# A change to a kernel

A Trainium2 kernel in raw Bass. Each change is traced through the code before it is run; then its result is given, and at the end why.

## The inputs

The reference program's inputs, by name, type and shape:

~~~text
x: float32 [12500, 256]
src: int32 [200000]
dst: int32 [200000]
L0_gnn_eps: float32 [1]
L0_gnn_W1: float32 [256, 512]
L0_gnn_b1: float32 [512]
L0_gnn_W2: float32 [512, 256]
L0_gnn_b2: float32 [256]
L0_gnn_gamma: float32 [256]
L0_gnn_beta: float32 [256]
L0_ffn_gate_w: float32 [256, 8]
L0_ffn_gate_b: float32 [8]
L0_ffn_w1: float32 [8, 256, 1024]
L0_ffn_b1: float32 [8, 1024]
L0_ffn_w2: float32 [8, 1024, 256]
L0_ffn_b2: float32 [8, 256]
~~~

## The kernel

This version passes the check below. Parts that the changes do not touch are left out, as marked.

~~~python
import math
from contextlib import ExitStack
from dataclasses import dataclass
import numpy as np
import concourse.bass as bass
from concourse import mybir
ALU = mybir.AluOpType
ACT = mybir.ActivationFunctionType
AX = mybir.AxisListType
RMAX = bass.bass_isa.ReduceOp.max
F32 = mybir.dt.float32
F16 = mybir.dt.float16
I32 = mybir.dt.int32
P = 128
N = 12500
D = 256
NE = 200000
NX = 8
F = 1024
CAP = -(-5 * N // (4 * NX))
# ... lines 21 to 24 left out
QT = 4
QN = QT * P
NQ = -(-N // QN)
NB = NQ * QT
# ... lines 29 to 37 left out
FIRST = tuple(sum(sum(tiles) for tiles in UNIT_TILES[:u]) for u in range(NU + 1))
HT = FIRST[NU]
# ... lines 40 to 49 left out
NG = -(-(ET - HT) // GT)
# ... lines 51 to 60 left out
SLOTS = QN * -(-CAP // QN)
SG = SLOTS // QN
ROW = D + 12
R5 = 5
# ... lines 65 to 67 left out
assert NQ % R5 == 0 and D == 2 * P and PAD_DST >= N
assert EP % PT == 0 and HT % PT == 0 and HI * P >= N and KEY <= 2 * D
MIX = 4
PIECES = 2
TILES, MIXED = {}, {}
# ... lines 73 to 85 left out
ORDER = sorted(AT, key=lambda q: AT[q]) + [NQ - 1]
assert sorted(ORDER) == list(range(NQ)) and PIECES * RG * MIX * XK == HI - HI % XK
# ... lines 88 to 98 left out
def walk(engine, stages, count, ring):
    def step(s):
        for stage, lag in stages:
            if 0 <= s - lag < count:
                stage(s - lag, (s - lag) % ring, (s - lag) // ring)
    for s in range(ring):
        step(s)
    with engine.Fori(1, count // ring - 1) as it:
        for j in range(ring):
            for stage, lag in stages:
                stage(it * ring + j - lag, (j - lag) % ring, it if j >= lag else it - 1)
    for s in range(count - ring, count + max(lag for _, lag in stages)):
        step(s)
def wait_count(engine, sem, value, register, step=1):
    if isinstance(value, int):
        engine.wait_ge(sem, value)
    else:
        engine.wait_ge(sem, register)
        engine.reg_add(register, register, step)
def counter(engine, name, start):
    register = engine.alloc_register(name)
    engine.reg_mov(register, start)
    return register
def at(q, n=1):
    return bass.ds(q * n, n)
def kernel_program(nc, x, src, dst, src_tail, dst_tail, eps, W1, b1, W2, b2, gamma, beta, gate_w, gate_b,
                   w1, xb1, w2, xb2, out):
    table = nc.dram_tensor("table", (P, NB, 2 * D), F16, kind="Internal").ap()
    rows_of = nc.dram_tensor("rows_of", (P, EP), I32, kind="Internal").ap()
    targets = nc.dram_tensor("targets", (P, EP), I32, kind="Internal").ap()
    buf = nc.dram_tensor("slot_rows", (NX * SLOTS, ROW), F32, kind="Internal").ap()
    with ExitStack() as whole:
# ... lines 131 to 137 left out
        halves = Halves(keep("halves", [P, 4, 2, DK * F], F16), keep("b1_two", [P, 2, FC], F32),
                        keep("tile_words", [1, NX // 2], I32))
        with ExitStack() as gnn:
            def hold(name, shape, dt):
                return gnn.enter_context(nc.sbuf_tensor(name, shape, dt))
            nodes = hold("nodes", [P, NQ, QT * D], F32)
            stats = hold("stats", [P, DK, NQ * 6], F32)
            gam = hold("gam", [P, DK], F32)
            bet = hold("bet", [P, DK], F32)
            with ExitStack() as edges:
                def lend(name, shape, dt):
                    return edges.enter_context(nc.sbuf_tensor(name, shape, dt))
                words, cols = halves.lend(I32, NG), halves.lend(I32, HG)
                plan = Plan(
                    cold=lend("cold", [P, NG * GT], F32), key=lend("key", [P, HT], F32), low=lend("low", [P, HT], F32),
                    words=words, cols=cols,
                    unit=lend("unit", [P, NU], I32), least=lend("least", [P, NG], F32),
                    above=lend("above", [P, NG], F32), below=lend("below", [P, NG], F32),
                    upper=lend("upper", [P, NU], F32), lower=lend("lower", [P, NU], F32),
                    general=lend("general", [P, 1], I32), base=lend("base", [P, NB], F32),
# ... lines 158 to 163 left out
                with ExitStack() as signals:
                    norm = stage_norm(nc, signals, x, src, dst, src_tail, dst_tail, eps, b1, b2, gamma, beta, table,
# ... lines 166 to 168 left out
                    stage_edges(nc, norm, halves, table, rows_of, targets, buf, ident, nodes, plan, stats, w1f, w2f, W1, W2, W1s,
# ... lines 170 to 223 left out
def stage_norm(nc, signals, x, src, dst, src_tail, dst_tail, eps, b1, b2, gamma, beta, table, rows_of, targets,
               ident, epsc, nodes, plan, halves, w1f, w2f, W1s, W2s, b1s, b2s, gam, bet):
    with ExitStack() as ctx:
        def sb(name, shape, dt):
            return ctx.enter_context(nc.sbuf_tensor(name, shape, dt))
        def sem(name):
            return signals.enter_context(nc.semaphore(name))
        xin = flat32(plan.counts).bitcast(F32)[:, 0:R5 * QT * D].rearrange("p (r t d) -> p r t d", r=R5, t=QT)
        src_all = flat32(w1f).bitcast(I32)[:, 0:EP]
        dsti = flat32(w2f).bitcast(I32)[:, 0:EP]
        ranges_of = flat32(w1f).bitcast(I32)[:, EP:EP + NP]
# ... lines 235 to 240 left out
        row_no = halves.lend(I32, EP)
# ... lines 242 to 247 left out
        block = rest[:, HT:HT + 2 * NP].bitcast(I32).rearrange("p (a n) -> p a n", a=2)
        block8 = rest[:, HT + 2 * NP:HT + 2 * NP + 2 * NG].rearrange("p (a n) -> p a n", a=2)
        hot_min = flat32(W2s)[:, 0:HT]
        bound = flat32(W2s)[:, HT:HT + NG]
        gmin = flat32(W1s)[:, 0:HG]
        gmini = flat32(W1s).bitcast(I32)[:, HG:2 * HG]
        spans = flat32(W1s)[:, 2 * HG:2 * HG + NG]
        spani = flat32(W1s).bitcast(I32)[:, 2 * HG + NG:2 * HG + 2 * NG]
        blocki = flat32(W2s).bitcast(I32)[:, HT + NG:HT + 3 * NG].rearrange("p (a g) -> p a g", a=2)
# ... lines 257 to 264 left out
        turnf = sb("n_turnf", [P, NU], I32)
# ... lines 266 to 275 left out
        def norm_sync(sp):
            def load(q, j, rnd):
                if not (isinstance(rnd, int) and rnd == 0):
                    sp.wait_ge(s_xn, q - R5 + 1)
                if isinstance(q, int) and q == NQ - 1:
                    sp.dma_start(xin[:, j, 0, :], x[q * QN:q * QN + P, :]).then_inc(s_x[j], 16)
                    sp.dma_start(xin[0:N - q * QN - P, j, 1, :], x[q * QN + P:N, :]).then_inc(s_x[j], 16)
# ... lines 283 to 289 left out
            for q in range(2):
                load(q, q, 0)
# ... lines 292 to 296 left out
            for q in range(2, R5):
                load(q, q, 0)
            for it in range(1, NQ // R5 - 1):
                for j in range(R5):
                    store(it * R5 + j - R5, j, it - 1)
                    load(it * R5 + j, j, it)
# ... lines 303 to 306 left out
            for q in range(NQ - R5, NQ):
                store(q - R5, q % R5, q // R5 - 1)
                load(q, q % R5, q // R5)
            for q in range(NQ - R5, NQ):
                store(q, q % R5, q // R5)
            for j in range(R5):
                sp.wait_ge(s_tab[j], 16 * (NQ // R5))
            sp.wait_ge(s_kept, 32)
        def norm_gpsimd(pool):
# ... lines 316 to 320 left out
            for a, b, least in BOUNDS:
                nc.gpsimd.memset(bound[:, a:b], float(least)).then_inc(s_const, 1)
# ... lines 323 to 338 left out
        def norm_scalar(act):
# ... lines 340 to 358 left out
            normed = counter(act, "n_normed", R5)
            walk(act, [(std, 0), (parts, 1)], NQ, R5)
            act.wait_ge(s_w, 64)
        def norm_vector(dve):
# ... lines 363 to 365 left out
            stat_seen = counter(dve, "n_stat_seen", R5 + 1)
# ... lines 367 to 374 left out
            def stat(q, j, rnd):
                if isinstance(q, int) and q == NQ - 1:
# ... lines 377 to 386 left out
            def norm(q, j, rnd):
# ... lines 388 to 398 left out
            def extremes():
# ... lines 400 to 402 left out
                for tiles, a, b in ((ends[:, hot_to], 0, HT // PT), (plan.cold[:, :], HT // PT, NP)):
                    by_four = tiles.rearrange("p (g t) -> p g t", t=PT)
# ... lines 405 to 409 left out
                dve.sem_inc(s_ends, 1)
            def sources():
# ... lines 412 to 419 left out
                dve.sem_inc(s_rows, 1)
                then(nc.vector.scalar_tensor_tensor(out=kone, in0=high, scalar=float(TW), in1=ends[:, hot_to],
                                                    op0=ALU.mult, op1=ALU.add))
            def windows():
# ... lines 424 to 446 left out
                then(nc.vector.tensor_tensor(wrong[3], block8[:, 0, :], bound, ALU.add))
# ... lines 448 to 493 left out
            def columns():
# ... lines 495 to 509 left out
            walk(dve, [(stat, 0), (norm, 1), (low, 2), (ranges, 0)], NQ, R5)
            windows()
            words()
            columns()
            dve.wait_ge(s_rng, link[0])
            dve.sem_inc(s_plan, 1)
        return Norm(norm_sync, norm_gpsimd, norm_scalar, norm_vector, s_tab, s_kept, s_lo, s_self, s_plan, s_id)
def stage_edges(nc, norm, halves, table, rows_of, targets, buf, ident, nodes, plan, stats, w1f, w2f, W1, W2, W1s, W2s, b1s,
                b2s):
    with ExitStack() as ctx:
        def sb(name, shape, dt):
            return ctx.enter_context(nc.sbuf_tensor(name, shape, dt))
        def psum(name, shape, dt):
            return ctx.enter_context(nc.psum_tensor(name, shape, dt))
        def sem(name):
            return ctx.enter_context(nc.semaphore(name))
        OR = 6
        BANKS = 4
        LAST = P * -(-(N - (NQ - 1) * QN) // P)
# ... lines 529 to 534 left out
        ranges_of = flat32(w1f).bitcast(I32)[:, EP:EP + NP]
        counts = plan.counts
        got = halves.lend(F16, RG, GT, 2 * D)
        idx = halves.lend(I32, RG, GT)
# ... lines 539 to 545 left out
        some = sb("e_some", [P, 2, PT], I32)
# ... lines 547 to 549 left out
        product = tally[:, BANKS - 1, :]
# ... lines 551 to 571 left out
        def ring_at(shift):
            return bass.ds(nc.s_assert_within(shift, 0, P - 1, skip_runtime_bounds_check_because="a remainder"), P)
# ... lines 574 to 579 left out
        def tiles_at(n, r):
            tiles = TILES.get(n, ())
            parts = (0, 0, 1, 2) if n in SPREAD or n == 0 else (0, 1, 2, 3)
            return tiles[len(tiles) * parts[r] // parts[RG]:len(tiles) * parts[r + 1] // parts[RG]]
# ... lines 584 to 594 left out
        with nc.Block() as block:
            @block.sync
            def _(sp):
                norm.sync(sp)
                def indices(n, r):
                    first = n * (RG * GT) + (HT + r * GT)
                    sp.dma_start(idx[:, r, :], rows_of[:, bass.ds(first, GT)]).then_inc(s_idx[r], 16)
                for r in range(RG):
                    indices(0, r)
                sp.wait_ge(norm.s_plan, 1)
# ... lines 605 to 630 left out
            def _(pool):
                norm.gpsimd(pool)
                pool.wait_ge(norm.s_kept, 32)
                nc.gpsimd.memset(zero[:, :], 0.0).then_inc(s_zero, 1)
                def gather(r):
                    for t in range(GT):
                        pool.indirect_dma_start(
                            got[:, r, t, :], None, table.rearrange("p h d -> (p h) d"),
                            bass.IndirectOffsetOnAxis(ap=idx[:, r, t:t + 1], axis=0)).then_inc(s_got[r], 16)
# ... lines 640 to 642 left out
                pinned = counter(pool, "pinned", 32)
                pool.wait_ge(norm.s_plan, 1)
                with pool.If(general_rounds(pool) > 0):
                    with pool.Fori(0, general_rounds(pool)):
                        pool.wait_ge(s_pin, pinned)
                        pool.reg_add(pinned, pinned, 32)
                        for t in range(PT):
                            pool.indirect_dma_start(
                                some_rows[:, t, :], None, table.rearrange("p h d -> (p h) d"),
                                bass.IndirectOffsetOnAxis(ap=some[:, 0, t:t + 1], axis=0)).then_inc(s_pgot, 16)
                    pool.wait_ge(s_zero, 1)
                done = counter(pool, "done", 2)
                free = counter(pool, "free", 1)
                have = counter(pool, "have", 32)
                with pool.Fori(0, SINGLE // RG):
                    for r in range(RG):
                        pool.wait_ge(s_idx[r], have)
                        pool.wait_ge(s_sum, done)
                        pool.reg_add(done, done, 1)
                        gather(r)
                    pool.reg_add(have, have, 16)
                with pool.Fori(0, NG // RG - SINGLE // RG - 1):
                    for r in range(RG):
                        pool.wait_ge(s_idx[r], have)
                        pool.wait_ge(s_free, free)
                        pool.reg_add(free, free, 1)
                        gather(r)
                    pool.reg_add(have, have, 16)
# ... lines 671 to 675 left out
            def _(pe):
                turn = counter(pe, "turn", 1)
                pe.sem_inc(s_pfree, 1)
                pe.wait_ge(s_init, 1)
                pe.wait_ge(norm.s_plan, 1)
                pe.wait_ge(norm.s_id, 2)
                with pe.If(general_rounds(pe) > 0):
                    with pe.Fori(0, general_rounds(pe)) as g:
                        first, end_ = block_range(pe, pe.value_load(ranges_of[0:1, at(g)], min_val=0, max_val=1 << 14))
                        pe.wait_ge(s_pgot, g * (16 * PT) + 16 * PT)
                        with pe.Fori(first, end_):
                            pe.wait_ge(s_phot, turn)
                            pe.wait_ge(s_padd, turn)
                            pe.reg_add(turn, turn, 1)
# ... lines 690 to 695 left out
                        pe.wait_ge(s_psum, pe.snap(pe.snap(turn) - 1))
                        pe.sem_inc(s_pfree, 1)
                    pe.reg_mov(turn, 1)
                pe.sem_inc(s_tile, OR)
                pe.sem_inc(s_used, 2)
# ... lines 701 to 712 left out
                def gathered(n, r):
# ... lines 714 to 716 left out
                    pe.reg_add(left, windows, 0)
                    with pe.Fori(0, left):
                        place = pe.snap(turn) % 2
                        pe.wait_ge(s_hot, turn)
                        pe.wait_ge(s_add, turn)
                        pe.reg_add(turn, turn, 1)
# ... lines 723 to 728 left out
                    pe.wait_ge(s_sum, turn)
                    pe.sem_inc(s_free, 1)
# ... lines 731 to 736 left out
                def piece(number):
# ... lines 738 to 741 left out
                    for k in range(width):
                        ins = nc.tensor.matmul(product, counts[:, k0 + k, 0:P], part[:, number % 2, k, :],
# ... lines 744 to 769 left out
                pe.reg_mov(turn, SINGLE + 1)
# ... lines 771 to 783 left out
                quad(NQ - 1, LAST)
            @block.scalar
            def _(act):
                norm.scalar(act)
                act.wait_ge(norm.s_lo, NQ)
                act.wait_ge(norm.s_self, 1)
# ... lines 790 to 813 left out
                act.wait_ge(norm.s_plan, 1)
# ... lines 815 to 823 left out
                quad(NQ - 1, LAST)
            @block.vector
            def _(dve):
                norm.vector(dve)
                turn = counter(dve, "turn", 1)
                last = counter(dve, "last", 0)
                nc.vector.memset(sums[:, :, :], 0.0).then_inc(s_init, 1)
                dve.wait_ge(s_init, 1)
                for q in range(OWN, NQ):
                    nc.vector.tensor_scalar(nodes[:, q, :], nodes[:, q, :], plan.selfs[:, 0:1], None,
                                            ALU.mult).then_inc(s_own2, 1)
                dve.wait_ge(norm.s_kept, 32)
                dve.wait_ge(s_own, OWN)
                dve.wait_ge(s_own2, NQ - OWN)
                def one_hot(rows, number, place, tiles, s_made):
                    nc.vector.tensor_scalar(rel[:, place, 0:tiles], rows, plan.base[:, block_no(number)], None,
                                            ALU.subtract).then_inc(s_made, 1)
                    dve.wait_ge(s_made, turn)
                    for t in range(tiles):
# ... lines 843 to 849 left out
                dve.sem_inc(s_padd, 1)
                with dve.If(general_rounds(dve) > 0):
                    with dve.Fori(0, general_rounds(dve)) as g:
# ... lines 853 to 856 left out
                        with dve.Fori(first, end_) as number:
                            one_hot(somef[:, :], dve.snap(number), 0, PT, s_prel).then_inc(s_phot, 1)
                            dve.wait_ge(s_psum, turn)
                            dve.wait_ge(s_padd, turn)
                            add_sums(0, dve.snap(number)).then_inc(s_padd, 1)
                            dve.reg_add(turn, turn, 1)
                    dve.wait_ge(s_padd, turn)
                    nc.vector.memset(sums[:, 0, 0:D], 0.0).then_inc(s_cleared, 1)
                    dve.wait_ge(s_cleared, 1)
                    dve.reg_mov(turn, 1)
                dve.sem_inc(s_sum, 1)
                dve.sem_inc(s_add, 1)
                dve.reg_mov(turn, SINGLE + 1)
                last_group = counter(dve, "last_group", SINGLE - 1)
# ... lines 871 to 893 left out
                def gathered(n, r):
# ... lines 895 to 898 left out
                    with dve.Fori(0, windows) as window:
                        place = dve.snap(dve.snap(turn) % 2)
# ... lines 901 to 903 left out
                        dve.wait_ge(s_rel, turn)
# ... lines 905 to 908 left out
                        dve.wait_ge(s_sum, turn)
                        dve.wait_ge(s_add, turn)
# ... lines 911 to 913 left out
                        dve.reg_add(turn, turn, 1)
# ... lines 915 to 924 left out
                def count(group):
# ... lines 926 to 930 left out
                    place = counts[:, :, bass.ds(column, TW)]
# ... lines 932 to 948 left out
                def spread(u, turns):
                    first = dve.snap(dve.value_load(plan.unit[0:1, u:u + 1], min_val=0, max_val=N) // P)
# ... lines 951 to 970 left out
                for n in range(NIT):
                    if n in MIXED and MIXED[n][1] == 0:
                        fold(MIXED[n][0])
                    for r in range(RG):
# ... lines 975 to 980 left out
                        if n in SPREAD and r == 0:
                            spread(SPREAD[n], n * RG + 2 if n * RG < SINGLE else turn)
                        for q in quads_at(n, r):
                            quad(q, n * RG + r + 2 if n * RG < SINGLE else turn)
                dve.wait_ge(s_sum, turn)
                dve.wait_ge(s_add, turn)
                then(add_window(dve.snap(dve.snap(dve.snap(turn) + 1) % 2), group_no(dve.snap(last_group))))
                quad(NQ - 1, turn)
                measure(NQ - 1, N - (NQ - 1) * QN)
@dataclass
class Route:
# ... lines 992 to 997 left out
    s_scat: object
# ... lines 999 to 1006 left out
def stage_route(nc, signals, x, gate_w, gate_b, buf, out, ident, epsc, nodes, stats, gam, bet, w1, xb1, w2, w1f, w2f,
                b1f, halves):
    with ExitStack() as ctx:
        def sb(name, shape, dt):
            return ctx.enter_context(nc.sbuf_tensor(name, shape, dt))
        def psum(name, shape, dt):
            return ctx.enter_context(nc.psum_tensor(name, shape, dt))
        def sem(name):
            return signals.enter_context(nc.semaphore(name))
# ... lines 1016 to 1050 left out
        tiles = sb("r_tiles", [1, 2, NX], I32)
        pad = sb("r_pad", [P, NB], F32)
        offset = sb("r_offset", [P, NB], F32)
        slots = sb("r_slots", [P, R5, QT], I32)
# ... lines 1055 to 1064 left out
        s_scat = [sem(f"r_scat{j}") for j in range(R5)]
# ... lines 1066 to 1071 left out
        def route_sync(sp):
# ... lines 1073 to 1075 left out
            def load(q, j, rnd):
                if not (isinstance(rnd, int) and rnd == 0):
                    sp.wait_ge(s_x2, q - R5 + 1)
                if isinstance(q, int) and q == NQ - 1:
                    sp.dma_start(xin[:, j, 0, :], x[q * QN:q * QN + P, :]).then_inc(s_x[j], 16)
                    sp.dma_start(xin[0:N - q * QN - P, j, 1, :], x[q * QN + P:N, :]).then_inc(s_x[j], 16)
# ... lines 1082 to 1084 left out
            def store(q, j, rnd):
                sp.wait_ge(s_x2, q + 1)
                if isinstance(q, int) and q == NQ - 1:
                    sp.dma_start(out[q * QN:q * QN + P, :], row[:, j, 0, 0:D]).then_inc(s_out[j], 16)
                    sp.dma_start(out[q * QN + P:N, :], row[0:N - q * QN - P, j, 1, 0:D]).then_inc(s_out[j], 16)
# ... lines 1090 to 1092 left out
            walk(sp, [(load, 0), (store, 3)], NQ, R5)
            for j in range(R5):
                sp.wait_ge(s_out[j], 16 * (NQ // R5) + (16 if j == (NQ - 1) % R5 else 0))
            for j in range(R5):
                sp.wait_ge(s_scat[j], 16 * QT * (NQ // R5))
        def route_gpsimd(pool):
# ... lines 1099 to 1108 left out
            bound = pool.to_reg(NX * SLOTS - 1)
            def scatter(q, j):
                pool.wait_ge(s_slot, q + 1)
                for t in range(QT):
                    pool.indirect_dma_start(
                        buf, bass.IndirectOffsetOnAxis(ap=slots[:, j, t:t + 1], axis=0), row[:, j, t, :], None,
                        bounds_check=bound, oob_is_err=False).then_inc(s_scat[j], 16)
            pool.wait_ge(s_rows, 1)
            for q in range(NQ):
                scatter(q, q % R5)
        def route_tensor(pe):
            def turn(q, j, rnd):
# ... lines 1121 to 1161 left out
            walk(pe, [(turn, 1), (counts, 4), (gate, 3), (turn_back, 2)], NQ, R5)
            pe.wait_ge(s_slot, NQ)
            nc.tensor.matmul(count[:, 0, :], ones[:, :], seen[:, NQ % R5, :], start=True, stop=True).then_inc(s_count, 1)
        def route_scalar(act):
# ... lines 1166 to 1170 left out
            def norm(q, j, rnd):
# ... lines 1172 to 1189 left out
            def columns(q, j, rnd):
# ... lines 1191 to 1194 left out
            walk(act, [(columns, 3), (rows, 2), (norm, 0), (std, 1)], NQ, R5)
# ... lines 1196 to 1198 left out
        def route_vector(dve):
# ... lines 1200 to 1215 left out
            nc.vector.tensor_scalar(pad[:, :], node1[:, :], float(N), SKIP, ALU.is_gt,
# ... lines 1217 to 1222 left out
            stat_seen = counter(dve, "r_stat_seen", R5)
            def add(q, j, rnd):
                dve.wait_ge(s_turn, q + 1)
                if isinstance(q, int) and q == NQ - 1:
# ... lines 1227 to 1229 left out
                if not (isinstance(rnd, int) and rnd == 0):
                    dve.wait_ge(s_out[j], rnd * 16)
                    dve.wait_ge(s_scat[j], rnd * (16 * QT))
# ... lines 1233 to 1242 left out
            def low_columns(q, j, rnd):
# ... lines 1244 to 1247 left out
            def norm(q, j, rnd):
# ... lines 1249 to 1318 left out
                placed(p, 1)
                placed(p, 2, nc.vector.tensor_reduce(pos[:, :], mine[:, :, :], AX.X, ALU.add))
                placed(p, 2)
                placed(p, 3, nc.vector.scalar_tensor_tensor(out=slot[:, :], in0=best[:, :], scalar=-float(SLOTS),
                                                            in1=pos[:, :], op0=ALU.mult, op1=ALU.add))
                placed(p, 4, nc.vector.tensor_scalar(over[:, :], pos[:, :], float(CAP), SKIP, ALU.is_gt, ALU.mult))
                placed(p, 4)
                placed(p, 5, nc.vector.tensor_tensor(slot2[:, :], slot[:, :], over[:, :], ALU.add))
                placed(p, 6, nc.vector.tensor_scalar(row[:, i, :, D + 2], node1[:, at(p, QT)], 1.0, None, ALU.mult))
                placed(p, 6)
                nc.vector.tensor_tensor(slots[:, i, :], slot2[:, :], offset[:, at(p, QT)],
                                        ALU.add).then_inc(s_slot, 1)
            walk(dve, [(low_columns, 3), (add, 1), (route, 3), (norm, 1)], NQ, R5)
            last_slots(NQ - 1, (NQ - 1) % R5)
            dve.wait_ge(s_count, NQ + 1)
            nc.vector.tensor_scalar(tiles[:, 0, :], count[0:1, 0, :], float(CAP), float(P - 1), ALU.min,
                                    ALU.add).then_inc(s_tiles, 1)
            dve.wait_ge(s_tiles, 1)
            nc.vector.tensor_scalar(tiles[:, 1, :], tiles[:, 0, :], 7, None, ALU.arith_shift_right).then_inc(s_tiles, 1)
# ... lines 1338 to 1343 stand in the diff
                                           in1=halves.w1h[:, 0, :, :], op0=ALU.mult, op1=ALU.subtract)
            nc.vector.scalar_tensor_tensor(out=halves.w2l[:, 0, :, :], in0=w2f[:, :, :], scalar=W_SCALE,
                                           in1=halves.w2h[:, 0, :, :], op0=ALU.mult, op1=ALU.subtract).then_inc(s_split, 1)
        return Route(route_sync, route_gpsimd, route_tensor, route_scalar, route_vector, s_out, s_scat, s_whi, s_split,
                     s_tiles)
def stage_experts(nc, route, buf, w1, xb1, w2, xb2, out, ident, w1f, w2f, b1f, halves):
    with ExitStack() as ctx:
        def sb(name, shape, dt):
            return ctx.enter_context(nc.sbuf_tensor(name, shape, dt))
        def psum(name, shape, dt):
            return ctx.enter_context(nc.psum_tensor(name, shape, dt))
        def sem(name):
            return ctx.enter_context(nc.semaphore(name))
        NS = NX * SG
        R8 = 2 * SG
        RR = 4
        RW = R8
        MB = 4
        GUARD, META = 6, 5
        w1h, w1l, w2h, w2l, b1s, words = halves.w1h, halves.w1l, halves.w2h, halves.w2l, halves.b1, halves.words
        b2s = sb("x_b2s", [P, 2, D], F32)
        row = sb("x_row", [P, RW, QT, ROW], F32)
        xn = sb("x_xn", [P, QT, D], F32)
        xTh = sb("x_xTh", [P, 2, DK, QN], F16)
        xTl = sb("x_xTl", [P, 2, DK, QN], F16)
        midf = sb("x_midf", [P, MB, QN], F32)
        midh = sb("x_midh", [P, 2, FC, QN], F16)
        midl = sb("x_midl", [P, 2, FC, QN], F16)
        ex = sb("x_ex", [P, QT, NX], F32)
        tot = sb("x_tot", [P, QT], F32)
        prob = sb("x_prob", [P, RW, QT], F32)
        gone = sb("x_gone", [P, QT], F32)
        nodei = sb("x_nodei", [P, RW, QT], I32)
        share = sb("x_share", [P, RW, QT], F32)
        b2p = sb("x_b2p", [P, 2, QT, D], F32)
        y = sb("x_y", [P, QT, D], F32)
        up1 = sb("x_up1", [P, QT, D], F32)
# ... lines 1381 to 1393 stand in the diff
            sem("x_down_s"), sem("x_exp"), sem("x_meta"), sem("x_yv"), sem("x_res_s"))
        def expert(j, rnd):
            return rnd * 2 + j // SG
        def tile_counts(engine):
            word = engine.alloc_register("round_word")
            engine.wait_ge(s_tiles, 3)
            def take(s, j, rnd):
                if j == 0:
                    engine.reg_mov(word, engine.value_load(words[0:1, at(rnd)], min_val=0, max_val=1023))
            def branch(own, j, work, skip, steps=1):
                if j == 0:
                    engine.reg_mov(own, word)
                used = engine.snap(engine.snap(own) % 32) if j < SG else engine.snap(engine.snap(own) // 32)
                base = j % SG * QT
                def between(low, high):
                    if high - low == 1:
                        return work(high * QT // steps) if high else skip()
                    middle = (low + high + 1) // 2
                    with engine.If(used > base + (middle - 1) * QT // steps):
                        between(middle, high)
                    with engine.Else():
                        between(low, middle)
                between(-1, steps)
            return take, branch
        with nc.Block() as block:
            @block.sync
            def _(sp):
                route.sync(sp)
                def weights(s, j, rnd):
                    e = expert(j, rnd)
                    if j % SG or (isinstance(s, int) and e + 1 >= NX):
                        return
                    if isinstance(s, int) and e == 0:
                        sp.wait_ge(s_split, 1)
                    else:
                        sp.wait_ge(s_res, e * SG)
                    fetch(e + 1, (j // SG + 1) % 2)
                def fetch(e, h):
                    load_expert(sp, nc, w1, xb1, w2, w1f, w2f, b1f, e, s_w)
                    bias(e, h)
                def bias(e, h):
                    sp.dma_start(b2s[:, h, :], xb2[at(e), :].broadcast_to((P, D))).then_inc(s_w, 16)
                def load(s, j, rnd):
                    if not (isinstance(s, int) and s < RW):
                        sp.wait_ge(s_res, s - RW + 1)
# ... lines 1439 to 1449 stand in the diff
                bound = pool.to_reg(N - 1)
                def low_hidden(s, j, rnd):
                    def work(tiles):
                        cols = slice(0, tiles * P)
                        if not (isinstance(s, int) and s < 2):
                            pool.wait_ge(s_down, s - 1)
                        for c in range(FC):
                            pool.wait_ge(s_mid, s * FC + c + 1)
                            nc.gpsimd.tensor_tensor(midl[:, j % 2, c, cols], midf[:, c % MB, cols], midh[:, j % 2, c, cols],
                                                    ALU.subtract).then_inc(s_mlo, 1)
                    def skip():
                        if not (isinstance(s, int) and s == 0):
                            pool.wait_ge(s_mlo, s * FC)
                        pool.sem_inc(s_mlo, FC)
                    branch(lows, j, work, skip, 2)
                def scatter(s, j, rnd):
                    def work(tiles):
# ... lines 1467 to 1489 stand in the diff
                take, branch = tile_counts(pe)
                ups = pe.alloc_register("ups_word")
                downs = pe.alloc_register("downs_word")
                def turn(s, j, rnd):
                    pe.wait_ge(s_xn, s + 1)
                    if not (isinstance(s, int) and s == 0):
                        pe.wait_ge(s_xlo, s)
                    for k in range(DK):
                        for t in range(QT):
                            ins = nc.tensor.transpose(turned[:, k, t * P:(t + 1) * P],
                                                      xn[:, t, k * P:(k + 1) * P], ident[:, :])
                    ins.then_inc(s_turn, 1)
                def product_up(s, j, rnd):
                    h = j // SG
                    def work(tiles):
                        pe.wait_ge(s_split, expert(j, rnd) + 1)
                        pe.wait_ge(s_xlo, s + 1)
                        for c in range(FC):
# ... lines 1508 to 1511 left out
                            for n, (w, x, k) in enumerate(passes):
                                ins = nc.tensor.matmul(up[:, c % MB, 0:tiles * P], w[:, h, k, cols],
                                                       x[:, j % 2, k, 0:tiles * P],
                                                       start=(n == 0), stop=(n == len(passes) - 1))
                            ins.then_inc(s_up, 1)
                    def skip():
                        if not (isinstance(s, int) and s == 0):
                            pe.wait_ge(s_up, s * FC)
                        pe.sem_inc(s_up, FC)
                    branch(ups, j, work, skip, QT)
                def product_down(s, j, rnd):
                    h = j // SG
                    def work(tiles):
                        pe.wait_ge(s_mlo, s * FC + FC)
                        if not (isinstance(s, int) and s == 0):
                            pe.wait_ge(s_yv, (s - 1) * GUARD + 1)
                        for t in range(tiles):
                            rows = slice(t * P, (t + 1) * P)
                            passes = [(m, w, k) for k in range(FC)
                                      for m, w in ((midh, w2h), (midh, w2l), (midl, w2h))]
                            for n, (m, w, k) in enumerate(passes):
                                ins = nc.tensor.matmul(down[:, t, :], m[:, j % 2, k, rows], w[:, h, k, :],
                                                       start=(n == 0), stop=(n == len(passes) - 1))
                        ins.then_inc(s_down, 1)
                    def skip():
                        if not (isinstance(s, int) and s == 0):
# ... lines 1538 to 1544 stand in the diff
                take, branch = tile_counts(act)
                mids = act.alloc_register("mids_word")
                def columns(s, j, rnd):
                    act.wait_ge(s_turn, s + 1)
                    if not (isinstance(s, int) and s < 2):
                        act.wait_ge(s_up, s * FC - FC)
                    nc.scalar.activation(xTh[:, j % 2, :, :], turned[:, :, :], ACT.Identity,
                                         scale=X_SCALE).then_inc(s_xT, 1)
                def expo(s, j, rnd):
                    act.wait_ge(s_row[j], rnd * 16 + 16)
                    if not (isinstance(s, int) and s == 0):
                        act.wait_ge(s_meta, s * META)
                    nc.scalar.activation(ex[:, :, :], row[:, j, :, D + 4:ROW], ACT.Exp).then_inc(s_exp, 1)
                def hidden(s, j, rnd):
                    h = j // SG
                    def work(tiles):
                        cols = slice(0, tiles * P)
                        if not (isinstance(s, int) and s < 2):
                            act.wait_ge(s_down, s - 1)
# ... lines 1564 to 1574 left out
                        if not (isinstance(s, int) and s < 2):
                            act.wait_ge(s_yv, (s - 2) * GUARD + 1)
                        for t in range(QT):
                            ins = nc.scalar.activation(b2p[:, j % 2, t, :], b2s[:, h, :], ACT.Identity,
                                                       scale=prob[:, j, t:t + 1])
                        ins.then_inc(s_b2p, 1)
                    def skip():
                        if not (isinstance(s, int) and s == 0):
                            act.wait_ge(s_mid, s * FC)
                            act.wait_ge(s_b2p, s)
                        act.sem_inc(s_mid, FC)
                        act.sem_inc(s_b2p, 1)
                    branch(mids, j, work, skip, 2)
                def split(s, j, rnd):
                    e = expert(j, rnd) + 1
                    if j % SG or (isinstance(s, int) and e >= NX):
                        return
                    if not (isinstance(s, int) and e == 1):
                        act.wait_ge(s_down, (e - 1) * SG)
                    high_weights(e, (j // SG + 1) % 2)
                def high_weights(e, h):
                    act.wait_ge(s_w, e * 64 + 16)
# ... lines 1597 to 1603 stand in the diff
                take, branch = tile_counts(dve)
                ends = dve.alloc_register("ends_word")
                firsts = dve.alloc_register("firsts_word")
                def norm(s, j, rnd):
                    dve.wait_ge(s_row[j], rnd * 16 + 16)
                    if not (isinstance(s, int) and s == 0):
                        dve.wait_ge(s_turn, s)
                    for t in range(QT):
                        ins = nc.vector.tensor_scalar(xn[:, t, :], row[:, j, t, 0:D], row[:, j, t, D:D + 1],
                                                      row[:, j, t, D + 1:D + 2], ALU.mult, ALU.add)
                    ins.then_inc(s_xn, 1)
                def split(s, j, rnd):
                    e = expert(j, rnd) + 1
                    if j % SG or (isinstance(s, int) and e >= NX):
                        return
                    low_weights(e, (j // SG + 1) % 2)
                def low_weights(e, h):
                    dve.wait_ge(s_whi, e + 1)
                    nc.vector.tensor_scalar(b1s[:, h, :], b1f[:, :], MID_SCALE, None, ALU.mult)
                    nc.vector.scalar_tensor_tensor(out=w1l[:, h, :, :], in0=w1f[:, :, :], scalar=W_SCALE,
                                                   in1=w1h[:, h, :, :], op0=ALU.mult, op1=ALU.subtract)
                    nc.vector.scalar_tensor_tensor(out=w2l[:, h, :, :], in0=w2f[:, :, :], scalar=W_SCALE,
                                                   in1=w2h[:, h, :, :], op0=ALU.mult, op1=ALU.subtract
                                                   ).then_inc(s_split, 1)
                def low_columns(s, j, rnd):
                    dve.wait_ge(s_xT, s + 1)
                    nc.vector.scalar_tensor_tensor(out=xTl[:, j % 2, :, :], in0=turned[:, :, :], scalar=X_SCALE,
                                                   in1=xTh[:, j % 2, :, :], op0=ALU.mult, op1=ALU.subtract
                                                   ).then_inc(s_xlo, 1)
# ... lines 1633 to 1639 stand in the diff
                    dve.wait_ge(s_meta, s * META + 2)
                    nc.vector.reciprocal(prob[:, j, :], tot[:, :]).then_inc(s_meta, 1)
                    nc.vector.scalar_tensor_tensor(out=nodei[:, j, :], in0=row[:, j, :, D + 2], scalar=-1.0,
                                                   in1=gone[:, :], op0=ALU.add, op1=ALU.add).then_inc(s_meta, 1)
# ... lines 1644 to 1651 stand in the diff
                        dve.wait_ge(s_b2p, s + 1)
                        if not (isinstance(s, int) and s == 0):
                            dve.wait_ge(s_res, s)
                        for t in range(tiles):
                            ins = nc.vector.scalar_tensor_tensor(out=y[:, t, :], in0=down[:, t, :], scalar=share[:, j, t:t + 1],
                                                                 in1=b2p[:, j % 2, t, :], op0=ALU.mult, op1=ALU.add)
                        ins.then_inc(s_yv, 1)
                    def skip():
                        if not (isinstance(s, int) and s == 0):
                            dve.wait_ge(s_yv, s * GUARD)
                        dve.sem_inc(s_yv, 1)
                    branch(firsts, j, work, skip)
                def finish(s, j, rnd):
                    r = j % RR
                    def then(k, ins):
                        ins.then_inc(s_yv, 1)
                        dve.wait_ge(s_yv, s * GUARD + k)
# ... lines 1669 to 1675 stand in the diff
                        then(4, nc.vector.tensor_scalar(fine[:, some, :], y[:, some, :], 0.0, 0.0, ALU.mult, ALU.is_equal))
                        nc.vector.tensor_tensor(up1[:, some, :], up1[:, some, :], dn1[:, some, :], ALU.add).then_inc(s_yv, 1)
# ... lines 1678 to 1684 stand in the diff
                        if not isinstance(s, int):
                            dve.reg_add(made_seen, made_seen, GUARD)
                            dve.reg_add(guard_seen, guard_seen, GUARD)
                        if not (isinstance(s, int) and s == 0):
                            dve.wait_ge(s_res, s)
# ... lines 1690 to 1696 stand in the diff
    from concourse.bass_utils import run_bass_kernel_spmd
    def edge_tiles(a):
        a = np.asarray(a)
        return np.ascontiguousarray(a[:EFULL * P].reshape(EFULL, P).T), np.ascontiguousarray(a[EFULL * P:, None])
    src_full, src_tail = edge_tiles(src)
    dst_full, dst_tail = edge_tiles(dst)
    arrays = {
        "x": x, "src": src_full, "dst": dst_full, "src_tail": src_tail, "dst_tail": dst_tail, "eps": L0_gnn_eps,
        "W1": L0_gnn_W1, "b1": L0_gnn_b1, "W2": L0_gnn_W2, "b2": L0_gnn_b2, "gamma": L0_gnn_gamma,
        "beta": L0_gnn_beta, "gate_w": L0_ffn_gate_w, "gate_b": L0_ffn_gate_b, "w1": L0_ffn_w1, "xb1": L0_ffn_b1,
        "w2": L0_ffn_w2, "xb2": L0_ffn_b2,
    }
    nc = bacc.Bacc("TRN2", target_bir_lowering=False, num_devices=1)
    ins, aps = {}, {}
    for name, a in arrays.items():
        a = np.ascontiguousarray(a)
        ins[f"in_{name}"] = a
        aps[name] = nc.dram_tensor(f"in_{name}", a.shape, mybir.dt.from_np(a.dtype), kind="ExternalInput").ap()
    out = nc.dram_tensor("out", (N, D), F32, kind="ExternalOutput").ap()
    kernel_program(nc, out=out, **aps)
    return run_bass_kernel_spmd(nc, [ins], core_ids=[0]).results[0]["out"]
~~~

## The check

Each version is built for the chip and then run in the instruction-level simulator with its race detector on. The run must end, and the outputs must be finite and agree with the reference within bounds. A version can fail by a data race, a semaphore race, a deadlock, NaN or inf, wrong values, a read of memory that it has not written, or a refusal by the build. The simulator fills memory that was never written with NaN and refuses most reads of bytes that still belong to an earlier tile. The race detector takes semaphore waits and drains, with what follows from them, as order. Queue order serves between TensorE's matmuls and transposes, except in the row-tile case below; on another engine it does not order a compute instruction's write after an earlier compute instruction's read, whatever the distance. It also counts as data races, when nothing orders them, two engines on one PSUM bank and 32-partition quadrant, reads included; two matmuls from different row tiles of one tiling mode into one bank and quadrant; and two Pool instructions in which different Q7 cores both read or both write the same 16 partitions, the cores being counted from each operand's start partition. A wait on an engine's compute instruction covers its earlier compute instructions. Most reads of SBUF or PSUM bytes last written under another tensor's name are refused, padding included.

## Change 1, to the kernel above

~~~diff
--- before.py
+++ after.py
@@ -1338,6 +1338,8 @@
             dve.wait_ge(s_tiles, 2)
             nc.vector.scalar_tensor_tensor(out=halves.words[:, :], in0=tiles[:, 1, 1:NX:2], scalar=32.0,
                                            in1=tiles[:, 1, 0:NX:2], op0=ALU.mult, op1=ALU.add).then_inc(s_tiles, 1)
+            for j in range(R5):
+                dve.wait_ge(s_scat[j], 16 * QT * (NQ // R5))
             dve.wait_ge(s_whi, 1)
             nc.vector.tensor_scalar(halves.b1[:, 0, :], b1f[:, :], MID_SCALE, None, ALU.mult)
             nc.vector.scalar_tensor_tensor(out=halves.w1l[:, 0, :, :], in0=w1f[:, :, :], scalar=W_SCALE,
@@ -1381,13 +1383,13 @@
         dn1 = sb("x_dn1", [P, QT, D], F32)
         fine = sb("x_fine", [P, QT, D], I32)
         res = sb("x_res", [P, RR, QT, D], F32)
-        still = sb("x_still", [16, D], F32)
+        nowhere = sb("x_nowhere", [16, 1], I32)
         s_still, s_b2p = sem("x_still_s"), sem("x_b2p_s")
         turned = psum("x_turned", [P, DK, QN], F32)
         up = psum("x_up", [P, MB, QN], F32)
         down = psum("x_down", [P, QT, D], F32)
         s_row = [sem(f"x_row{j}") for j in range(RW)]
-        s_scat = [sem(f"x_scat{j}") for j in range(RW)]
+        s_scat, s_landed = sem("x_scat"), sem("x_landed")
         s_w, s_whi, s_split, s_tiles = sem("x_w"), route.s_whi, route.s_split, route.s_tiles
         s_xn, s_turn, s_xT, s_xlo, s_up, s_mid, s_mlo, s_down, s_exp, s_meta, s_yv, s_res = (
             sem("x_xn_s"), sem("x_turn"), sem("x_xT_s"), sem("x_xlo"), sem("x_up_s"), sem("x_mid_s"), sem("x_mlo"),
@@ -1439,11 +1441,11 @@
                     sp.dma_start(row[:, j, :, :],
                                  buf[at(s, QN), :].rearrange("(t p) d -> p t d", p=P)).then_inc(s_row[j], 16)
                 bias(0, 0)
-                walk(sp, [(load, 0), (weights, 4)], NS, R8)
+                walk(sp, [(load, 0), (weights, 3)], NS, R8)
             @block.gpsimd
             def _(pool):
                 route.gpsimd(pool)
-                ready = counter(pool, "x_ready", R8 + 1 - 4)
+                ready = counter(pool, "x_ready", R8 + 1 - 3)
                 take, branch = tile_counts(pool)
                 lows = pool.alloc_register("lows_word")
                 sent = pool.alloc_register("sent_word")
@@ -1467,23 +1469,24 @@
                         for t in range(tiles):
                             pool.indirect_dma_start(
                                 out, bass.IndirectOffsetOnAxis(ap=nodei[:, j, t:t + 1], axis=0),
-                                res[:, j % RR, t, :], None, bounds_check=bound, oob_is_err=False).then_inc(s_scat[j], 16)
-                        skip(tiles)
-                    def skip(tiles=0):
-                        for t in range(tiles, QT):
-                            pool.indirect_dma_start(
-                                out, bass.IndirectOffsetOnAxis(ap=nodei[0:16, j, t:t + 1], axis=0),
-                                still[:, :], None, bounds_check=bound, oob_is_err=False
-                            ).then_inc(s_scat[j], 16)
+                                res[:, j % RR, t, :], None, bounds_check=bound, oob_is_err=False).then_inc(s_scat, 16)
+                        pool.reg_add(sent_now, sent_now, 16 * QT)
                     wait_count(pool, s_res, s + 1, ready)
-                    branch(sent, j, work, skip)
+                    pool.wait_ge(s_scat, sent_now)
+                    pool.sem_inc(s_landed, 1)
+                    branch(sent, j, work, lambda: None)
                 pool.wait_ge(s_row[0], 16)
-                nc.gpsimd.memset(still[:, :], 0.0).then_inc(s_still, 1)
                 nc.gpsimd.memset(res[:, :, :, :], 0.0).then_inc(s_still, 1)
+                nc.gpsimd.memset(nowhere[:, :], N + 1).then_inc(s_still, 1)
                 pool.wait_ge(s_still, 2)
-                walk(pool, [(take, 0), (low_hidden, 2), (scatter, 4)], NS, R8)
-                for j in range(RW):
-                    pool.wait_ge(s_scat[j], 16 * QT * (NS // RW))
+                pool.indirect_dma_start(out, bass.IndirectOffsetOnAxis(ap=nowhere[:, :], axis=0), res[0:16, 0, 0, :], None,
+                                        bounds_check=bound, oob_is_err=False).then_inc(s_scat, 16)
+                pool.wait_ge(s_scat, 16)
+                pool.sem_inc(s_still, 1)
+                sent_now = counter(pool, "x_sent_now", 16)
+                walk(pool, [(take, 0), (low_hidden, 1), (scatter, 3)], NS, R8)
+                pool.wait_ge(s_scat, sent_now)
+                pool.sem_inc(s_landed, 1)
             @block.tensor
             def _(pe):
                 route.tensor(pe)
@@ -1538,7 +1541,7 @@
                             pe.wait_ge(s_down, s)
                         pe.sem_inc(s_down, 1)
                     branch(downs, j, work, skip, QT)
-                walk(pe, [(take, 0), (turn, 1), (product_up, 2), (product_down, 3)], NS, R8)
+                walk(pe, [(take, 0), (turn, 0), (product_up, 1), (product_down, 2)], NS, R8)
             @block.scalar
             def _(act):
                 route.scalar(act)
@@ -1597,7 +1600,7 @@
                     nc.scalar.activation(w1h[:, h, :, :], w1f[:, :, :], ACT.Identity, scale=W_SCALE)
                     nc.scalar.activation(w2h[:, h, :, :], w2f[:, :, :], ACT.Identity, scale=W_SCALE
                                          ).then_inc(s_whi, 1)
-                walk(act, [(take, 0), (expo, 0), (columns, 1), (hidden, 2), (split, 4)], NS, R8)
+                walk(act, [(take, 0), (expo, 0), (columns, 0), (hidden, 1), (split, 3)], NS, R8)
             @block.vector
             def _(dve):
                 route.vector(dve)
@@ -1633,7 +1636,7 @@
                 def meta(s, j, rnd):
                     dve.wait_ge(s_exp, s + 1)
                     if not (isinstance(s, int) and s < RW):
-                        dve.wait_ge(s_scat[j], rnd * (16 * QT))
+                        dve.wait_ge(s_landed, s - RW + 2)
                     nc.vector.tensor_reduce(tot[:, :], ex[:, :, :], AX.X, ALU.add).then_inc(s_meta, 1)
                     nc.vector.tensor_scalar(gone[:, :], row[:, j, :, D + 2], 0.5, SKIP, ALU.is_lt,
                                             ALU.mult).then_inc(s_meta, 1)
@@ -1644,8 +1647,8 @@
                     dve.wait_ge(s_meta, s * META + 3)
                     nc.vector.tensor_scalar(share[:, j, :], prob[:, j, :], 1.0 / (MID_SCALE * W_SCALE), None,
                                             ALU.mult).then_inc(s_meta, 1)
-                made_seen = counter(dve, "x_made_seen", (R8 - 4) * GUARD + 1)
-                guard_seen = counter(dve, "x_guard_seen", (R8 - 4) * GUARD + 5)
+                made_seen = counter(dve, "x_made_seen", (R8 - 3) * GUARD + 1)
+                guard_seen = counter(dve, "x_guard_seen", (R8 - 3) * GUARD + 5)
                 def product(s, j, rnd):
                     def work(tiles):
                         dve.wait_ge(s_down, s + 1)
@@ -1669,7 +1672,7 @@
                     def work(tiles):
                         some = slice(0, tiles)
                         if isinstance(s, int) and s < RR:
-                            dve.wait_ge(s_still, 2)
+                            dve.wait_ge(s_still, 3)
                         wait_count(dve, s_yv, s * GUARD + 1, made_seen, GUARD)
                         nc.vector.tensor_scalar(up1[:, some, :], y[:, some, :], 0.0, 1e4, ALU.is_gt, ALU.mult).then_inc(s_yv, 1)
                         nc.vector.tensor_scalar(dn1[:, some, :], y[:, some, :], 0.0, -1e4, ALU.is_lt, ALU.mult).then_inc(s_yv, 1)
@@ -1678,7 +1681,7 @@
                         wait_count(dve, s_yv, s * GUARD + 5, guard_seen, GUARD)
                         then(6, nc.vector.copy_predicated(up1[:, some, :], fine[:, some, :], y[:, some, :]))
                         if not (isinstance(s, int) and s < RR):
-                            dve.wait_ge(s_scat[(j - RR) % RW], (rnd + j // RR) * (16 * QT))
+                            dve.wait_ge(s_landed, s - RR + 2)
                         nc.vector.tensor_tensor(res[:, r, some, :], up1[:, some, :], row[:, j, some, 0:D],
                                                 ALU.add).then_inc(s_res, 1)
                     def skip():
@@ -1690,7 +1693,7 @@
                         dve.sem_inc(s_yv, GUARD - 1)
                         dve.sem_inc(s_res, 1)
                     branch(ends, j, work, skip, 2)
-                walk(dve, [(take, 0), (product, 4), (low_columns, 1), (norm, 0), (meta, 0), (split, 5), (finish, 4)], NS, R8)
+                walk(dve, [(take, 0), (norm, 0), (meta, 0), (split, 4), (product, 3), (finish, 3), (low_columns, 0)], NS, R8)
 def kernel(x, src, dst, L0_gnn_eps, L0_gnn_W1, L0_gnn_b1, L0_gnn_W2, L0_gnn_b2, L0_gnn_gamma, L0_gnn_beta,
            L0_ffn_gate_w, L0_ffn_gate_b, L0_ffn_w1, L0_ffn_b1, L0_ffn_w2, L0_ffn_b2):
     import concourse.bacc as bacc
~~~

### Trace

1. The hunks in order.
- Route vector tail: waits on `s_scat[0..4]` before the first weight split.
- Experts' tensors: `still` [16, D] F32 becomes `nowhere` [16, 1] I32. Eight scatter semaphores become `s_scat` and `s_landed`.
- SP: `weights` lag 4 to 3. Pool: `ready` starts at R8 + 1 - 3.
- Pool scatter: one semaphore, register `sent_now`, no dummy scatters on skip, one initial out-of-range scatter, lags 1 and 3.
- PE lags 0, 1, 2. ACT lags 0, 0, 1, 3. DVE: new lags and order; waits on `s_landed`; `made_seen` and `guard_seen` restarted; `s_still` 3.

2. Constants. CAP = 1954, SLOTS = 2048, SG = 4, NS = 32, R8 = RW = 8, RR = 4, QT = 4, NQ = 25. `walk` runs steps 0..7, the loop for it = 1, 2 (steps 8..23), then step 24 onward.

3. Added route wait: 16 * QT * (NQ // R5) = 320. `scatter(q, q % R5)` gives each semaphore 5 quads of 4 DMAs, so 320. Could it block? Pool's scatters need `s_rows` and `s_slot` only, and the DVE has passed `last_slots` before this wait. `s_tiles` 3 comes earlier too. It closes.

4. Start values. In the loop the first lag-3 index is 8 - 3 = 5. `ready` must be s + 1 = 6, and 8 + 1 - 3 = 6. `made_seen` must be 5 * 6 + 1 = 31, and (8 - 3) * 6 + 1 = 31; `guard_seen` is 35 = 5 * 6 + 5. `finish`'s skip adds GUARD to both, so branches agree. `sent_now` starts at 16, the initial DMA.

5. The landing protocol. In scatter(s): wait `s_res` >= s + 1, wait `s_scat` >= `sent_now`, `sem_inc(s_landed, 1)`, then perhaps four DMAs and `sent_now` += 64. When `s_landed` = s + 1, scatters 0..s-1 have landed, so scatter(k) needs k + 2.
- finish(s) overwrites res[:, s % 4] of s - 4: needs s - 2; the code has `s - RR + 2`. At s = 4 it is 2, at the loop's s = 5 it is 3, at s = 31 it is 29.
- meta(s) overwrites nodei[:, s % 8] of s - 8: needs s - 6; the code has `s - RW + 2`, 2 at s = 8.
Can an intermediate count satisfy `s_scat`? The Trainium skill's DMA page warns about two DMAs sharing one semaphore with partial counts. Here the awaited value is always the total of everything issued, so no partial completion meets it. The increment is a sequencer operation, but it follows a wait for the DMAs themselves. A skipped branch leaves `sent_now` alone and issues nothing. It closes.

6. The initial scatter. `nowhere` is set to 12501, above `bound` = N - 1 = 12499, with `oob_is_err=False`: nothing is written. Sources res[0:16, 0, 0, :] and the indices are memset and `s_still` >= 2 is waited on. Then `s_scat` >= 16 and `s_still` becomes 3. DVE waits for 3 before res for s < 4; for s >= 4 even after skips, `s_landed` follows the same Pool waits. `nowhere` is last in allocation order where `still` was, and smaller, so earlier tensors keep their places; its memset follows `s_row[0]` >= 16. `out` stores were awaited by SP before that load. It closes.

7. Scatter always covers four tiles, since its branch has steps = 1. Tiles that finish did not write hold zeros or older sums, initialized. Their nodei entries were already scattered that way before the change.

8. Does the new schedule deadlock? At step t:
- DVE norm(t) needs turn(t-1), PE step t-1.
- meta(t) needs expo(t), first on ACT step t, which needs meta(t-1). Its `s_landed` >= t - 6 is raised at Pool step t-4.
- DVE split(t-4) needs ACT split(t-4), step t-1.
- product(t-3) needs product_down(t-3), PE step t-1, and b2p(t-3), ACT step t-2.
- finish(t-3) needs `s_landed` >= t - 5, raised in scatter(t-6), Pool step t-3.
- low_columns(t) needs columns(t), which needs turn(t), which needs norm(t), earlier in this DVE step.
- PE turn(t) also needs low_columns(t-1); product_up(t-1) the same; product_down(t-2) needs low_hidden(t-2), Pool step t-1, and `s_yv` from product(t-3), DVE step t.
- ACT columns(t) needs product_up(t-2); hidden(t-1) needs product_up(t-1), product_down(t-3) and product(t-3).
- Pool low_hidden(t-1) needs hidden(t-1); scatter(t-3) needs finish(t-3).
The tight pair is product_down(t-2) against DVE step t. Product comes before low_columns there and asks nothing of PE step t. No cycle.

9. Weights, expert e. SP fetches e at step 4e-1, needing `s_res` >= 4(e-1), finish(4e-5), DVE step 4e-2. ACT splits at 4e-1 after `s_down` >= 4(e-1), so readers of the same half, expert e-2, are done. DVE splits at 4e; PE first uses it at step 4e+1. For e = 1, SP waits `s_split` >= 1 after load(3), given by the route tail. Could the fetch of e+1 (SP step 4e+3, `s_res` >= 4e) overwrite w1f while low_weights(e) reads? That split is at DVE step 4e, finish(4e-1) at 4e+2, and meta(4e+1) between them waits on DVE's own later increments, covering the split even if finish skips.

10. Rings under shorter lags. xTh[s % 2] waits `s_up` >= (s-1) * FC. xTl follows through `s_xT`. `turned` is rewritten only after `s_xlo` >= s, past both ACT and DVE reads. xn waits `s_turn` >= s. midh and midl wait for product_down(s-2). b2p waits for product(s-2). `down` waits for product(s-1). None of these relied on the old lag. PSUM turned, up and down take 2 + 4 + 2 = 8 banks, unchanged. The waits inside `up` are left out and unchanged.

11. Is prob(s) complete when hidden(s) reads it at ACT step s+1? Expo(s+1) precedes it there and waits `s_meta` >= (s+1) * 5. For s = 31 there is no expo(32). Then hidden's `s_yv` >= 29 * 6 + 1 is met by product(29), DVE step 32, issued after meta(31) at step 31; if product(29) is skipped, used is 0 and hidden(31) skips too. When product_up works, `s_xlo` >= 32 also covers meta(31), because low_columns stands last in the step. nodei(31): scatter works only if used > 8, when finish(29), DVE step 32, worked and covers meta(31), and later waits on `s_res` carry it.

12. Branch words. `take` has lag 0 and reloads at multiples of 8; each stage copies the word at its own j == 0, steps 8k + lag with lag at most 3. The copy precedes the reload. The empty Else for scatter emits no instruction; nothing printed depends on one.

13. Weighing. No fault was found. The riskiest new access is DVE's write of res[:, r] against the scatter DMA four steps earlier, closed by `dve.wait_ge(s_landed, s - RR + 2)` with Pool's `pool.wait_ge(s_scat, sent_now)`. The remaining doubt lies in left-out waits of `hidden` and the empty Else. The forecast is a pass.

Verdict before the run: it passes the check (chance of passing: 84 in 100).

### Result

The version failed with a semaphore race.

~~~text
SemaphoreRace: PE (I-34149) waits for semaphore $244 x_yv >= 19, which can be met by DVE (I-50154) (incremented it to 19) and also by DVE (I-50192) (incremented it to 24): on hardware the wait may pass after either.
~~~

## Why change 1 failed

Another version passed the same check. Against the failing version:

~~~diff
--- before.py
+++ after.py
@@ -1685,8 +1685,8 @@
                         nc.vector.tensor_tensor(res[:, r, some, :], up1[:, some, :], row[:, j, some, 0:D],
                                                 ALU.add).then_inc(s_res, 1)
                     def skip():
+                        wait_count(dve, s_yv, s * GUARD + 1, made_seen, GUARD)
                         if not isinstance(s, int):
-                            dve.reg_add(made_seen, made_seen, GUARD)
                             dve.reg_add(guard_seen, guard_seen, GUARD)
                         if not (isinstance(s, int) and s == 0):
                             dve.wait_ge(s_res, s)
~~~

`x_yv` >= 19 is `pe.wait_ge(s_yv, (s - 1) * GUARD + 1)` at s = 4, meant for product(3). The increment to 24 is `dve.sem_inc(s_yv, GUARD - 1)` in finish(3)'s `skip`: 19 + 5. At s = 3, a Python integer, that `skip` touches neither counter register and waits only for `s_res` >= 3; in the loop it advances `made_seen` without waiting on `s_yv`.

Likely path: `branch` uses one step for product, two for finish. At base 12 product works if used > 8 and finish skips if used <= 10, so used is 9 or 10. Product's increment then comes at completion, while the sequencer's five can land first: 18 + 5 = 23 passes the wait.

Before the change, meta stood between product and finish, and its waits on later DVE increments covered product. The new `walk` makes them adjacent. The deciding rule is in the message and the PSUM page: a sequencer increment does not wait for dispatched engine work to complete.

The repair's `wait_count(dve, s_yv, s * GUARD + 1, made_seen, GUARD)` restores the order; it is a cure. A chip is exposed too: product_down(4) can write `down` while product(3) reads it, a bank collision by the PSUM page. In this path finish does not use that y. The chip was not run.

The trace in hindsight. Step 10 went wrong: "`down` waits for product(s-1). None of these relied on the old lag." It named the increment that was meant and never asked which others could reach 19. Step 4 treated finish's `skip` as register bookkeeping ("so branches agree") and missed that its `dve.sem_inc(s_yv, GUARD - 1)` follows no wait on `s_yv`. Step 8 tested the new order only for deadlock.

The printed `walk` line shows meta leaving the gap between product and finish. Evaluating `between` for steps 1 and 2 at base 12 gives the mixed case, used 9 or 10. Inside one expert the next product_down would skip, since its base is higher. At s = 4 a new expert starts at base 0, so PE does wait. The landing protocol, start values and ring arithmetic of steps 4, 5 and 6 stand on recount.

To carry over. When stages on one engine are reordered, look for each bare `sem_inc` that now follows an engine instruction incrementing the same semaphore, and find the wait between them, or the order that puts the `sem_inc` after the other engine's wait for that instruction's increment. Evaluate paired branches separately when their step counts differ.
